# A change to a kernel

A Trainium2 kernel in raw Bass. Each change is traced through the code before it is run; then its result is given, and at the end why.

## The inputs

From the reference program:

~~~python
kernel_name = 'mk_recurrent_d1_jaxref_r8_073b31'
_drawn_inputs = setup_inputs
def setup_inputs(seed: int=0):
    np.random.seed(seed)
    _w = jnp.asarray
    def _L0_attn_setup():
        import jax, jax.numpy as jnp
        import numpy as np
        D_MODEL = 256
        NHEAD = 16
        LN_EPS = 1e-05
        key = jax.random.key(seed)
        ks = jax.random.split(key, 6)
        scale = 1.0 / np.sqrt(D_MODEL)
        return {'x': jax.random.normal(ks[0], (4, 512, D_MODEL), dtype=jnp.float32), 'Wq': jax.random.normal(ks[1], (D_MODEL, D_MODEL), dtype=jnp.float32) * scale, 'Wv': jax.random.normal(ks[2], (D_MODEL, D_MODEL), dtype=jnp.float32) * scale, 'Wg': jax.random.normal(ks[3], (D_MODEL, D_MODEL), dtype=jnp.float32) * scale, 'Wo': jax.random.normal(ks[4], (D_MODEL, D_MODEL), dtype=jnp.float32) * scale, 'beta': jnp.full((NHEAD,), -0.2, dtype=jnp.float32), 'ln_g': jnp.ones((D_MODEL,), dtype=jnp.float32), 'ln_b': jnp.zeros((D_MODEL,), dtype=jnp.float32)}
    _L0_attn_in = _L0_attn_setup()
    def _L0_ffn_setup():
        import jax, jax.numpy as jnp
        import numpy as np
        NUM_EXPERTS = 8
        TOP_K = 2
        key = jax.random.key(seed)
        ks = jax.random.split(key, 5)
        B, L, D, H = (2, 256, 256, 512)
        return {'layer_input': jax.random.normal(ks[0], (B, L, D), jnp.float32), 'router_weight': jax.random.normal(ks[1], (NUM_EXPERTS, D), jnp.float32) * 0.02, 'w_in': jax.random.normal(ks[2], (NUM_EXPERTS, 2 * H, D), jnp.float32) * 0.02, 'w_out': jax.random.normal(ks[3], (NUM_EXPERTS, D, H), jnp.float32) * 0.02, 'bias': jax.random.normal(ks[4], (D,), jnp.float32) * 0.02}
    _L0_ffn_in = _L0_ffn_setup()
    _d = {'L0_attn_x': _L0_attn_in['x'], 'L0_attn_Wq': _L0_attn_in['Wq'], 'L0_attn_Wv': _L0_attn_in['Wv'], 'L0_attn_Wg': _L0_attn_in['Wg'], 'L0_attn_Wo': _L0_attn_in['Wo'], 'L0_attn_beta': _L0_attn_in['beta'], 'L0_attn_ln_g': _L0_attn_in['ln_g'], 'L0_attn_ln_b': _L0_attn_in['ln_b'], 'L0_ffn_router_weight': _L0_ffn_in['router_weight'], 'L0_ffn_w_in': _L0_ffn_in['w_in'], 'L0_ffn_w_out': _L0_ffn_in['w_out'], 'L0_ffn_bias': _L0_ffn_in['bias']}
    _x0 = _d['L0_attn_x']
    _d['L0_attn_x'] = jax.random.normal(jax.random.fold_in(jax.random.key(seed), 1), (8, 512, 256), dtype=_x0.dtype)
    del _x0
    return _d
def setup_inputs(seed=0):
    import zlib
    import numpy as np
    out = dict(_drawn_inputs(seed))
    spreads = {'L0_attn_beta': (-0.20000000298023224, 0.6),
     'L0_attn_ln_g': (1.0, 0.6),
     'L0_attn_ln_b': (0.0, 0.8)}
    factors = {'L0_attn_Wq': 6.976,
     'L0_attn_Wv': 6.883,
     'L0_attn_Wg': 7.312,
     'L0_attn_Wo': 6.877,
     'L0_ffn_router_weight': 8.0,
     'L0_ffn_w_in': 8.0,
     'L0_ffn_w_out': 8.0,
     'L0_ffn_bias': 37.82}
    for name, (base, spread) in spreads.items():
        noise = np.random.default_rng([zlib.crc32(name.encode()), seed]).standard_normal(out[name].shape)
        drawn = base * np.exp(spread * noise) if base else spread * noise
        out[name] = jnp.asarray(drawn.astype(out[name].dtype))
    for name, factor in factors.items():
        out[name] = (out[name] * factor).astype(out[name].dtype)
    return out
~~~

## The kernel

This version passes the check below. Parts that the changes do not touch are left out, as marked.

~~~python
from contextlib import ExitStack
import numpy as np
import concourse.bass as bass
from concourse import mybir
F32, F16, I32 = mybir.dt.float32, mybir.dt.float16, mybir.dt.int32
ALU, ACT, AX = mybir.AluOpType, mybir.ActivationFunctionType, mybir.AxisListType
P = 128
B, S, D = 8, 512, 256
T = B * S
NT = T // P
KD = D // P
TPC = S // P
CH = B
NH = 16
E, HID, TOPK = 8, 512, 2
KH = HID // P
BLOCK = 256
SB = BLOCK // P
PAIRS = TOPK * T // BLOCK
SINGLES = E - 1
BLOCKS = PAIRS + SINGLES
UNIT_ROWS = P
LIST = PAIRS + E
REGION = T + BLOCK
SLOTS = E * REGION + BLOCK
META = 4
ROW = D + META
EW = KD * 2 * HID + KH * D
W_CHUNKS = CH - 2
PIECES = 4
PIECE = E * EW // (W_CHUNKS * PIECES)
STAGES = 4
X_EARLY = 7
AHEAD = 4
GROUPS = 2
GT = NT // GROUPS
GC = CH // GROUPS
WSCALE = 16.0
EPS = 1e-5
MASKED = -3.0e38
ROWS_OUT = T + P
N_SCATTERS = TOPK * NT
SCATTERS_FIRST = 14
SCATTERS_EACH = 8
def repeat(eng, peeled, end, stride, body):
    for i in range(0, peeled, stride):
        body(i)
    with eng.Fori(peeled, end - stride + 1, stride) as i:
        body(i)
def units(b):
    return SB if not isinstance(b, int) or b < PAIRS else 1
def scatters_before(b, i):
    if not isinstance(b, int):
        return b if i == 0 else b - 1
    return sum(units(a) for a in range(i, b, 2))
def scatters_other(b, i):
    if not isinstance(b, int):
        return b if i == 0 else b + 1
    return sum(units(a) for a in range(1 - i, b, 2))
def build(nc, x, wq, wv, wg, wo, beta, ln_g, ln_b, router, w_exp, bias, out):
    ctx = ExitStack()
    with ctx:
        def sb(name, shape, dt=F32):
            return ctx.enter_context(nc.sbuf_tensor(name, shape, dt))
        def sem(name):
            return ctx.enter_context(nc.semaphore(name))
        slots_dram = nc.dram_tensor("slots_dram", (SLOTS, ROW), F32).ap()
        y_dram = nc.dram_tensor("y_dram", (ROWS_OUT, D), F32).ap()
        w_raw = sb("w_raw", [P, E * EW])
        w_hi = w_raw[:, 0:E * EW // 2].bitcast(F16)
        w_lo = w_raw[:, E * EW // 2:E * EW].bitcast(F16)
        xst = w_raw[:, E * EW - NT * D:E * EW].rearrange("p (t d) -> p t d", d=D)
        rows_raw = sb("rows_raw", [P, NT * ROW])
        rows = rows_raw[:, :].rearrange("p (t r) -> p t r", r=ROW)
        xs_raw = sb("xs_raw", [P, NT * D])
        xnT = xs_raw[:, :].bitcast(F16).rearrange("p (c q n) -> p c q n", c=CH, q=2 * KD)
        s_all = xs_raw[:, :].rearrange("p (t d) -> p t d", d=D)
        WORK = 5 * KD * S + STAGES * PIECE
        work = sb("work", [P, WORK])
        at = [0]
        def part(raw, words):
            at[0] += words
            return raw[:, at[0] - words:at[0]]
        def recurrence_buffers(raw):
            n = KD * S
            return (part(raw, n).rearrange("p (m n) -> p m n", m=KD),
                    part(raw, n).rearrange("p (m n) -> p m n", m=KD),
                    part(raw, n // 2).bitcast(F16).rearrange("p (m n) -> p m n", m=KD),
                    part(raw, n // 2).bitcast(F16).rearrange("p (m n) -> p m n", m=KD))
        z = part(work, KD * S).rearrange("p (j d) -> p j d", d=D)
        gate = part(work, KD * S).rearrange("p (m n) -> p m n", m=KD)
        x_early = work[:, at[0]:WORK].rearrange("p (t d) -> p t d", d=D)
        early_buffers = recurrence_buffers(work)
        wst = part(work, STAGES * PIECE).rearrange("p (s n) -> p s n", s=STAGES)
        assert at[0] == WORK and X_EARLY * TPC * D == WORK - 2 * KD * S
        wat_st = work[:, 0:4 * KD * D].rearrange("p (a k d) -> p a k d", a=4, k=KD)
        at[0] = 0
        slot_in = [part(rows_raw, SB * ROW).rearrange("p (s r) -> p s r", r=ROW) for _ in range(2)]
        xT = [part(rows_raw, KD * BLOCK).bitcast(F16).rearrange("p (q n) -> p q n", q=2 * KD)
              for _ in range(2)]
        sil = [part(rows_raw, 2 * BLOCK).rearrange("p (m n) -> p m n", m=2) for _ in range(2)]
# ... lines 102 to 115 left out
        at[0] = 0
        res = [part(w_raw, TPC * D).rearrange("p (t d) -> p t d", t=TPC) for _ in range(CH)]
        x_late = part(w_raw, (CH - X_EARLY) * TPC * D).rearrange("p (t d) -> p t d", d=D)
        assert at[0] <= E * EW
        def x_of(c):
            return (x_early[:, c * TPC:(c + 1) * TPC, :] if c < X_EARLY else
                    x_late[:, (c - X_EARLY) * TPC:(c - X_EARLY + 1) * TPC, :])
        at[0] = (E - 3) * EW // 2
        def routing(shape, dims, dt=F32, words=None):
            a = part(w_raw, (words or int(np.prod(shape))))
            a = a.bitcast(dt) if dt is not F32 else a
            return a.rearrange(f"p ({' '.join(dims)}) -> p {' '.join(dims)}", **dict(zip(dims, shape)))
# ... lines 128 to 152 left out
        rt = sb("rt", [P, KD, 2, E], F16)
        ident32 = sb("ident32", [P, P])
        fill32 = sb("fill32", [P, ROW])
        cols = sb("cols", [P, 4, KD])
        neg_half = sb("neg_half", [P, TPC])
        spare = sb("spare", [P, 7])
        bn = [sb(f"bn{i}", [P, TPC, 6]) for i in range(AHEAD)]
        mv = [sb(f"mv{i}", [P, TPC, 2]) for i in range(AHEAD)]
        stat = [sb(f"stat{i}", [P, 3, TPC]) for i in range(AHEAD)]
        pad_row = sb("pad_row", [1, E], I32)
        blk_e = sb("blk_e", [P, BLOCKS])
        blk_off = sb("blk_off", [1, BLOCKS], I32)
        blk_row = sb("blk_row", [1, BLOCKS], I32)
        pos_i = [sb(f"pos_i{c}", [P, NT], I32) for c in range(TOPK)]
        bankA, bankB, bankC, bankD = [
            ctx.enter_context(nc.psum_tensor(f"bank{n}", [P, 2, 512], F32)) for n in "ABCD"]
        AB = [bankA, bankB]
        logits_ps = bankD[:, 0, 0:NT * E].rearrange("p (t e) -> p t e", t=NT)
        rank_ps = bankD[:, 1, 0:E * NT].rearrange("p (g e t) -> p g e t", g=GROUPS, e=E)
        total_ps = bankD[:, 1, E * NT:2 * E * NT].rearrange("p (g e t) -> p g e t", g=GROUPS, e=E)
        slots_ps = [bankD[:, i, :].rearrange("p (k n) -> p k n", k=KD) for i in range(2)]
        def gt_ps(i):
            return AB[i][:, 0, :].rearrange("p (m n) -> p m n", m=KH)
        def flat(a):
            return a.rearrange("p m n -> p (m n)")
        first_slots_ps = [bankB[:, i, :].rearrange("p (k n) -> p k n", k=KD) for i in range(2)]
        def slots_ps_of(b, i):
            return first_slots_ps[i] if isinstance(b, int) and b < 2 else slots_ps[i]
        x_loaded = [sem(f"x_loaded{i}") for i in range(2)]
        rt_loaded, wat_loaded, cols_loaded, y_started = map(
            sem, ("rt_loaded", "wat_loaded", "cols_loaded", "y_started"))
        wst_loaded = [sem(f"wst_loaded{i}") for i in range(STAGES)]
        consts, pool_step = sem("consts"), sem("pool_step")
        rt_hi, rt_split = sem("rt_hi"), sem("rt_split")
        lam_th, lam_ready = sem("lam_th"), sem("lam_ready")
        wat_hi_ready, wat_lo_ready = sem("wat_hi_ready"), sem("wat_lo_ready")
        bn_done, x_var, x_rstd, x_norm = map(sem, ("bn_done", "x_var", "x_rstd", "x_norm"))
        xt_ps, xt_hi_ready, xt_lo_ready = map(sem, ("xt_ps", "xt_hi_ready", "xt_lo_ready"))
        logits_done, route_step, chosen_ready, ranks_done = map(
            sem, ("logits_done", "route_step", "chosen_ready", "ranks_done"))
        tops_ready, th_ready, routed = map(sem, ("tops_ready", "th_ready", "routed"))
        blocks_ready, rows_scattered, pads_filled = map(
            sem, ("blocks_ready", "rows_scattered", "pads_filled"))
        v_ps, q_ps, g_ps, yt_ps, zt_ps, o_ps = map(
            sem, ("v_ps", "q_ps", "g_ps", "yt_ps", "zt_ps", "o_ps"))
        states_ready, prod_ready, ybn_done, y_var, y_rstd, z_ready = map(
            sem, ("states_ready", "prod_ready", "ybn_done", "y_var", "y_rstd", "z_ready"))
        w_ready, gate_ready, p_ready, p_hi_ready, p_lo_ready, s_ready = map(
            sem, ("w_ready", "gate_ready", "p_ready", "p_hi_ready", "p_lo_ready", "s_ready"))
        w_hi_ready, w_lo_ready = sem("w_hi_ready"), sem("w_lo_ready")
        x_early_loaded, x_late_loaded = sem("x_early_loaded"), sem("x_late_loaded")
        slot_loaded = [sem(f"slot_loaded{i}") for i in range(2)]
        slot_t_ps, slot_hi_ready, slot_lo_ready, h_ps, y_ps, y_sb = map(
            sem, ("slot_t_ps", "slot_hi_ready", "slot_lo_ready", "h_ps", "y_ps", "y_sb"))
        sil_ready, g_ready, g_hi_ready, g_split = map(
            sem, ("sil_ready", "g_ready", "g_hi_ready", "g_split"))
        one_h_ps, one_sil, one_g, one_gt_ps, one_g_hi, one_split = map(
            sem, ("one_h_ps", "one_sil", "one_g", "one_gt_ps", "one_g_hi", "one_split"))
        meta_ready, one_meta_loaded, one_meta_ready, dest_ready = map(
            sem, ("meta_ready", "one_meta_loaded", "one_meta_ready", "dest_ready"))
        y_scattered = [sem(f"y_scattered{i}") for i in range(2)]
        y_loaded = [sem(f"y_loaded{c}") for c in range(CH)]
        moe_silu, gated, dve_added = map(sem, ("moe_silu", "gated", "dve_added"))
        stored = sem("stored")
        x_v = x.rearrange("(t p) d -> p t d", p=P)
        out_v = out.rearrange("(t p) d -> p t d", p=P)
        y_v = y_dram.rearrange("(t p) d -> p t d", p=P)
        slots_v = slots_dram.rearrange("(n p) r -> p n r", p=P)
        w_exp_v = w_exp.rearrange("p (n w) -> p n w", w=PIECE)
        block = ctx.enter_context(nc.Block())
        @block.sync
        def _(sp):
            def load_x(g):
                for i in range(2):
                    if not isinstance(g, int) or g >= 2:
                        sp.wait_ge(x_loaded[i], g * 8)
                    sp.dma_start(xst[:, bass.ds(g * TPC + i * TPC, TPC), :],
                                 x_v[:, bass.ds(g * TPC + i * TPC, TPC), :]).then_inc(x_loaded[i], 16)
            repeat(sp, 2, CH, 2, load_x)
            def load_w(c):
                for i in range(PIECES):
                    if not isinstance(c, int) or c * PIECES + i >= STAGES:
                        sp.wait_ge(w_lo_ready, c * PIECES + (i + 1 - STAGES))
                    sp.dma_start(wst[:, i % STAGES, :], w_exp_v[:, bass.ds(c * PIECES + i, 1), :].rearrange(
                        "p a w -> p (a w)")).then_inc(wst_loaded[i % STAGES], 16)
            for c in range(3):
                load_w(c)
            sp.wait_ge(blocks_ready, 1)
            no_tokens = fill32[:, :].unsqueeze(1).to_broadcast([P, SB, ROW])
            sp.dma_start(slots_v[:, E * REGION // P:, :], no_tokens).then_inc(pads_filled, 16)
            for e in range(E):
                row = sp.value_load(pad_row[0:1, e:e + 1], min_val=0, max_val=SLOTS - BLOCK)
                sp.dma_start(slots_dram[bass.ds(row, BLOCK), :].rearrange("(s p) r -> p s r", p=P),
                             no_tokens).then_inc(pads_filled, 16)
            with sp.Fori(3, W_CHUNKS) as c:
                load_w(c)
            for t in range(0, NT, 2 * TPC):
                sp.dma_start(y_v[:, t:t + 2 * TPC, :], bias.unsqueeze(1).to_broadcast([P, 2 * TPC, D]))\
                  .then_inc(y_started, 16)
            sp.dma_start(y_v[:, NT, :], bias).then_inc(y_started, 16)
            sp.wait_ge(pads_filled, 16 * (E + 1))
            sp.wait_ge(rows_scattered, 16 * N_SCATTERS)
            def load_slots(b, i):
                if not isinstance(b, int) or b >= 2:
                    sp.wait_ge(slot_t_ps, b - 1)
                if not isinstance(b, int) or 2 <= b < PAIRS + 2:
                    sp.wait_ge(meta_ready, b - 1)
                row = sp.value_load(blk_row[0:1, bass.ds(b, 1)], min_val=0, max_val=E * REGION // P)
                sp.dma_start(slot_in[i][:, 0:units(b), :], slots_v[:, bass.ds(row, units(b)), :])\
                  .then_inc(slot_loaded[i], 16)
            def two(b):
                load_slots(b, 0)
                load_slots(b + 1, 1)
                for c in range(b - 2, min(b, X_EARLY)) if isinstance(b, int) and b >= 2 else ():
                    if c == 0:
                        sp.wait_ge(w_lo_ready, W_CHUNKS * PIECES)
                        sp.wait_ge(o_ps, CH)
                    tiles = slice(c * TPC, (c + 1) * TPC)
                    sp.dma_start(x_early[:, tiles, :], x_v[:, tiles, :]).then_inc(x_early_loaded, 16)
                if isinstance(b, int) and b == X_EARLY + 1:
                    for n in range(SINGLES):
                        row = sp.value_load(blk_row[0:1, PAIRS + n:PAIRS + n + 1], min_val=0,
                                            max_val=E * REGION // P)
                        sp.dma_start(one_in[:, n:n + 1, :], slots_v[:, bass.ds(row, 1), D:ROW])\
                          .then_inc(one_meta_loaded, 16)
            repeat(sp, X_EARLY + 3, PAIRS, 2, two)
            for b in range(PAIRS, BLOCKS):
                load_slots(b, b % 2)
            sp.wait_ge(y_ps, BLOCKS)
            sp.dma_start(x_late, x_v[:, X_EARLY * TPC:, :]).then_inc(x_late_loaded, 16)
            for i in range(2):
                sp.wait_ge(y_scattered[i], 16 * scatters_before(BLOCKS, i))
            for c in range(CH):
                sp.dma_start(res[c], y_v[:, c * TPC:(c + 1) * TPC, :]).then_inc(y_loaded[c], 16)
            for c in range(CH):
                sp.wait_ge(dve_added, c + 1)
                sp.dma_start(out_v[:, c * TPC:(c + 1) * TPC, :], res[c]).then_inc(stored, 16)
            sp.wait_ge(stored, 16 * CH)
        @block.gpsimd
        def _(pool):
            n = [0]
            def step(ins):
                n[0] += 1
                ins.then_inc(pool_step, 1)
                pool.wait_ge(pool_step, n[0])
            step(pool.memset(fill32[:, :], 0.0))
            step(pool.iota(fill32[:, D + META - 1:D + META], [[1, 1]], base=T, channel_multiplier=1,
                           allow_small_or_imprecise_dtypes=True))
            pool.nop().then_inc(consts, 1)
            pool.memset(neg_half[:, :], -0.5)
            pool.memset(spare[:, :], 0.0)
            pool.memset(ident32[:, :], 0.0)
            pool.memset(not_before[:, :], -1.0)
            step(pool.memset(ones16[:, :], 1.0))
            pool.affine_select(out=ident32[:, :], in_=ident32[:, :], compare_op=ALU.not_equal, fill=1.0,
                               base=0, pattern=[[-1, P]], channel_multiplier=1)
            step(pool.affine_select(out=not_before[:, :], in_=not_before[:, :], compare_op=ALU.is_ge, fill=0.0,
                                    base=0, pattern=[[-1, P]], channel_multiplier=1))
            pool.nop().then_inc(consts, 1)
            def rstd(i, var_ready, count, out_ready):
                pool.wait_ge(var_ready, count)
                pool.tensor_scalar(stat[i][:, 2, :], mv[i][:, :, 0], -1.0, None, ALU.mult)
                step(pool.tensor_scalar(stat[i][:, 0, :], mv[i][:, :, 1], EPS, None, ALU.add))
                step(pool.tensor_tensor(stat[i][:, 1, :], stat[i][:, 0, :], neg_half[:, :], ALU.pow))
                pool.tensor_tensor(stat[i][:, 2, :], stat[i][:, 2, :], stat[i][:, 1, :],
                                   ALU.mult).then_inc(out_ready, 1)
            for g in range(AHEAD - 1):
                rstd(g, x_var, g + 1, x_rstd)
            pool.iota(e_of[:, :, :], [[0, NT], [1, E]], base=0, channel_multiplier=0,
                      allow_small_or_imprecise_dtypes=True)
            pool.iota(tok_row[:, :], [[P, NT]], base=0, channel_multiplier=1,
                      allow_small_or_imprecise_dtypes=True)
            for a, pairs, odds in ((pair_of, (0, [[1, PAIRS]]), (PAIRS, [[1, E // 2], [0, 2]])),
                                   (odd_of, (SINGLES, [[1, PAIRS]]), (0, [[1, E]])),
                                   (unit_of, (0, [[SB, PAIRS]]), (SB * PAIRS, [[1, E]]))):
                for part_of, (first, pattern) in ((a[:, 0:PAIRS], pairs), (a[:, PAIRS:LIST], odds)):
                    pool.iota(part_of, pattern, base=first, channel_multiplier=0,
                              allow_small_or_imprecise_dtypes=True)
            step(pool.memset(n_pair[:, E:E + 1], 0.0))
            pool.iota(region[:, :], [[REGION, E]], base=0, channel_multiplier=0,
                      allow_small_or_imprecise_dtypes=True)
            step(pool.memset(seg[:, :, :], 1.0))
            step(pool.memset(seg[:, :, 0:1], 0.0))
            pool.nop().then_inc(consts, 1)
            for g in range(AHEAD - 1, CH):
                if g >= AHEAD:
                    pool.wait_ge(x_norm, g + 1 - AHEAD)
                rstd(g % AHEAD, x_var, g + 1, x_rstd)
            scatters = [(pos_i[k][:, t:t + 1], rows[:, t, :]) for t in range(NT) for k in range(TOPK)]
            def scatter(first, end):
                for a in range(first, end):
                    slot, row = scatters[a]
                    if a % (TOPK * GT) == 0:
                        pool.wait_ge(routed, a // (TOPK * GT) + 1)
                    pool.indirect_dma_start(
                        out=slots_dram, out_offset=bass.IndirectOffsetOnAxis(slot, 0),
                        in_=row, in_offset=None,
                        bounds_check=SLOTS - 1, oob_is_err=False).then_inc(rows_scattered, 16)
            done = SCATTERS_FIRST
            scatter(0, done)
            for c in range(CH):
# ... lines 354 to 364 left out
                e_b = blk_e[:, bass.ds(b, 1)].to_broadcast([P, SB])
                pool.tensor_tensor(is_first[i][:, :], slot_in[i][:, :, D], e_b, ALU.subtract)\
                    .then_inc(pool_step, 1)
                pool.wait_ge(pool_step, b * 3 + n_meta + 1)
                pool.tensor_tensor(spare[:, i:i + 1], spare[:, 6:7], spare[:, 6:7], ALU.add)
                pool.tensor_scalar(is_first[i][:, :], is_first[i][:, :], 0.0, None, ALU.is_equal)\
                    .then_inc(pool_step, 1)
                pool.wait_ge(pool_step, b * 3 + n_meta + 2)
                pool.tensor_tensor(gate_c[i][:, :], slot_in[i][:, :, D + 1], is_first[i][:, :], ALU.mult)\
                    .then_inc(pool_step, 1)
                pool.wait_ge(pool_step, b * 3 + n_meta + 3)
                pool.tensor_tensor(gate_c[i][:, :], gate_c[i][:, :], slot_in[i][:, :, D + 2], ALU.add)
                pool.tensor_copy(dest_f[i][:, :], slot_in[i][:, :, D + 3]).then_inc(meta_ready, 1)
            def meta_ones():
                pool.wait_ge(one_meta_loaded, 16 * SINGLES)
                before = n_meta + 3 * PAIRS
                pool.tensor_tensor(one_first, one_in[:, :, 0], blk_e[:, PAIRS:BLOCKS], ALU.subtract)\
                    .then_inc(pool_step, 1)
                pool.wait_ge(pool_step, before + 1)
                pool.tensor_scalar(one_first, one_first, 0.0, None, ALU.is_equal).then_inc(pool_step, 1)
                pool.wait_ge(pool_step, before + 2)
                pool.tensor_tensor(one_gate, one_in[:, :, 1], one_first, ALU.mult).then_inc(pool_step, 1)
                pool.wait_ge(pool_step, before + 3)
                pool.tensor_tensor(one_gate, one_gate, one_in[:, :, 2], ALU.add)
                pool.tensor_copy(one_dest, one_in[:, :, 3]).then_inc(one_meta_ready, 1)
            def scatter_y(b, i, first=False):
                ones = isinstance(b, int) and b >= PAIRS
                pool.wait_ge(y_sb, b + 1)
                if first:
                    pool.wait_ge(y_started, 16 * (NT // (2 * TPC) + 1))
                else:
                    pool.wait_ge(y_scattered[1 - i], 16 * scatters_other(b, i))
                if ones:
                    behind = one_spare[:, b - PAIRS:b - PAIRS + 1]
                    pool.tensor_tensor(behind, spare[:, 6:7], spare[:, 6:7], ALU.add)
                else:
                    pool.wait_ge(meta_ready, b + 1)
                    if not isinstance(b, int) or b >= 2:
                        pool.wait_ge(y_scattered[i], 16 * scatters_before(b, i))
                    pool.tensor_tensor(spare[:, 2 + i:3 + i], spare[:, 6:7], spare[:, 6:7], ALU.add)
                    pool.tensor_copy(dest[i][:, :], dest_f[i][:, :]).then_inc(dest_ready, 1)
                    pool.wait_ge(dest_ready, b + 1)
                    pool.tensor_tensor(behind_cast[:, i:i + 1], spare[:, 6:7], spare[:, 6:7], ALU.add)
                for s in range(units(b)):
                    to = one_dest[:, b - PAIRS:b - PAIRS + 1] if ones else dest[i][:, s:s + 1]
                    pool.indirect_dma_start(
                        out=y_dram, out_offset=bass.IndirectOffsetOnAxis(to, 0),
                        in_=ys[i][:, s, :], in_offset=None, bounds_check=ROWS_OUT - 1,
                        oob_is_err=True, compute_op=ALU.add).then_inc(y_scattered[i], 16)
            pool.wait_ge(rows_scattered, 16 * N_SCATTERS)
            meta(0, 0, True)
            meta(1, 1, True)
            scatter_y(0, 0, True)
            with pool.Fori(2, PAIRS - 1, 2) as b:
                meta(b, 0, False)
                scatter_y(b - 1, 1)
                meta(b + 1, 1, False)
                scatter_y(b, 0)
            meta_ones()
            scatter_y(PAIRS - 1, 1)
            pool.wait_ge(one_meta_ready, 1)
            for b in range(PAIRS, BLOCKS):
                scatter_y(b, b % 2)
        @block.scalar
        def _(act):
            act.dma_start(rt_st[:, :, :], router).then_inc(rt_loaded, 16)
            for n, a in enumerate((wq, wv, wg, wo)):
                act.dma_start(wat_st[:, n, :, :], a.rearrange("(k p) d -> p k d", p=P))\
                   .then_inc(wat_loaded, 16)
            for n, a in enumerate((beta, ln_g, ln_b)):
                act.dma_start(cols[:, n, :], a).then_inc(cols_loaded, 16)
            act.wait_ge(consts, 2)
            act.activation(spare[:, 3:4], spare[:, 2:3], ACT.Silu)
            act.wait_ge(rt_loaded, 16)
            act.activation(rt[:, :, 0, :], rt_st[:, :, :], ACT.Copy, scale=WSCALE).then_inc(rt_hi, 1)
            def norm_x(g):
                i = g % AHEAD
                act.wait_ge(x_rstd, g + 1)
                for j in range(g * TPC, (g + 1) * TPC):
                    last = act.activation(rows[:, j, 0:D], xst[:, j, :], ACT.Identity,
                                          bias=stat[i][:, 2, j % TPC:j % TPC + 1],
                                          scale=stat[i][:, 1, j % TPC:j % TPC + 1])
                last.then_inc(x_norm, 1)
            def high_xt(g, i):
                act.wait_ge(xt_ps, g + 1)
                act.activation(xnT[:, g, 0:KD, :], AB[i][:, :, :], ACT.Copy).then_inc(xt_hi_ready, 1)
            def route_gates(g):
                tiles = slice(g * GT, (g + 1) * GT)
                act.wait_ge(tops_ready, g + 1)
                act.activation(th[:, tiles], th[:, tiles], ACT.Tanh, scale=0.5 / WSCALE).then_inc(th_ready, 1)
            norm_x(0)
            act.wait_ge(cols_loaded, 48)
            act.activation(cols[:, 3, :], cols[:, 0, :], ACT.Tanh, scale=0.5).then_inc(lam_th, 1)
            for g in range(1, CH):
                norm_x(g)
                high_xt(g - 1, 1 - g % 2)
                if g == GC + 1:
                    act.wait_ge(wat_loaded, 64)
                    act.activation(wat_hi[:, :, :, :], wat_st, ACT.Copy, scale=WSCALE)\
                       .then_inc(wat_hi_ready, 1)
                if g == GC + 2:
                    route_gates(0)
            high_xt(CH - 1, 1)
            route_gates(1)
            def affine(c, buffers=early_buffers):
                _, w, _, _ = buffers
                act.wait_ge(zt_ps, c)
                if not isinstance(c, int) or c >= 2:
                    act.wait_ge(p_lo_ready, KD * (c - 1))
                for m in range(KD):
                    act.activation(w[:, m, :], bankD[:, m, :], ACT.Identity, bias=cols[:, 2, m:m + 1],
                                   scale=cols[:, 1, m:m + 1]).then_inc(w_ready, 1)
            def split_p(c, buffers=early_buffers):
                _, w, p_hi, _ = buffers
                if not isinstance(c, int) or c >= 2:
                    act.wait_ge(o_ps, c - 1)
                for m in range(KD):
                    act.wait_ge(p_ready, KD * (c - 1) + m + 1)
                    act.activation(p_hi[:, m, :], w[:, m, :], ACT.Copy).then_inc(p_hi_ready, 1)
            def convert_w(c, i):
                act.wait_ge(wst_loaded[i % STAGES], c * (PIECES // STAGES * 16) + (i // STAGES * 16 + 16))
                act.activation(w_hi[:, bass.ds((c * PIECES + i) * PIECE, PIECE)], wst[:, i % STAGES, :],
                               ACT.Copy, scale=WSCALE).then_inc(w_hi_ready, 1)
            def keep_s(c):
                act.wait_ge(o_ps, c)
                act.activation(s_all[:, bass.ds(c * TPC - TPC, TPC), :].rearrange("p t d -> p (t d)"),
                               bankC[:, :, :].rearrange("p a b -> p (a b)"), ACT.Copy,
                               scale=1.0 / WSCALE).then_inc(s_ready, 1)
# ... lines 493 to 517 left out
            def high_slots(b, i, first):
                act.wait_ge(slot_t_ps, b + 1)
                if isinstance(b, int) and b >= PAIRS + 2:
                    act.wait_ge(one_h_ps, b - PAIRS - 1)
                elif not first:
                    act.wait_ge(h_ps, b * 2 - 2)
                n = units(b) * P
                act.activation(xT[i][:, 0:KD, 0:n], slots_ps_of(b, i)[:, :, 0:n], ACT.Copy)\
                   .then_inc(slot_hi_ready, 1)
            def half(b, i, j, before):
                n = units(b) * P
                act.wait_ge(h_ps, b * 2 + j + 1)
                if before >= 1:
                    act.wait_ge(g_ready, b * 2 - 1 + j)
                act.activation(sil[j][:, :, 0:n], AB[j][:, :, 0:n], ACT.Silu,
                               scale=1.0 / WSCALE).then_inc(sil_ready, 1)
                act.wait_ge(g_ready, b * 2 + j + 1)
                if before >= 2:
                    act.wait_ge(y_ps, b - 1)
                act.activation(g_hi[i][:, 2 * j:2 * j + 2, 0:n], g32[j][:, :, 0:n], ACT.Copy)\
                   .then_inc(g_hi_ready, 1)
            def halves(b, i, before, last=False):
                half(b, i, 0, before)
                if not last:
                    high_slots(b + 1, 1 - i, before == 0)
                half(b, i, 1, before)
# ... lines 544 to 572 left out
            for c in range(CH):
                act.wait_ge(y_loaded[c], 16)
                act.activation(res[c], res[c], ACT.Silu).then_inc(moe_silu, 1)
        @block.vector
        def _(dve):
            n = [0]
            def step(ins):
                n[0] += 1
                ins.then_inc(route_step, 1)
                dve.wait_ge(route_step, n[0])
# ... lines 583 to 596 left out
            def low_xt(g, i):
                dve.wait_ge(xt_hi_ready, g + 1)
                dve.tensor_tensor(xnT[:, g, KD:2 * KD, :], AB[i][:, :, :], xnT[:, g, 0:KD, :],
                                  ALU.subtract).then_inc(xt_lo_ready, 1)
# ... lines 601 to 610 left out
            def choose(g):
                tiles = slice(g * GT, (g + 1) * GT)
                def by_token(a):
                    return a[:, tiles].unsqueeze(2).to_broadcast([P, GT, E])
                lg_g, lg2_g = logits_ps[:, tiles, :], lg2[:, tiles, :]
                cand_g, e_g = cand[:, tiles, :], e_of[:, tiles, :]
                dve.wait_ge(logits_done, (g + 1) * GC)
                dve.wait_ge(consts, 3)
                for c, src in enumerate((lg_g, lg2_g)):
                    step(dve.tensor_reduce(top[c][:, tiles], src, AX.X, ALU.max))
                    step(dve.tensor_tensor(cand_g, src, by_token(top[c]), ALU.is_equal))
                    step(dve.scalar_tensor_tensor(cand_g, cand_g, -16.0, e_g, ALU.mult, ALU.add))
                    step(dve.tensor_reduce(least[c][:, tiles], cand_g, AX.X, ALU.min))
                    step(dve.tensor_tensor(oh[c][:, tiles, :], cand_g, by_token(least[c]), ALU.is_equal))
                    if c == 0:
                        step(dve.scalar_tensor_tensor(lg2_g, oh[0][:, tiles, :], MASKED, lg_g,
                                                      ALU.mult, ALU.add))
                dve.tensor_tensor(chosen[:, g, :, :].rearrange("p e t -> p t e"), oh[0][:, tiles, :],
                                  oh[1][:, tiles, :], ALU.add).then_inc(chosen_ready, 1)
                dve.tensor_tensor(th[:, tiles], top[0][:, tiles], top[1][:, tiles], ALU.subtract)\
                   .then_inc(tops_ready, 1)
            def count(g):
                run_g, slot_g = run[:, g, :, :], slot_of[:, g, :, :]
                flat = "p e t -> p (e t)"
                dve.wait_ge(ranks_done, g + 1)
                step(dve.tensor_tensor_scan(run_g.rearrange(flat), seg[:, :, :].rearrange(flat),
                                            total_ps[:, g, :, :].rearrange(flat), 0.0, ALU.mult, ALU.add))
                step(dve.tensor_tensor(slot_g, run_g, rank_ps[:, g, :, :], ALU.add))
            def place(g):
                tiles = slice(g * GT, (g + 1) * GT)
                slot_g, cand_g = slot_of[:, g, :, :], cand[:, tiles, :]
                start = region if g == 0 else base
                step(dve.tensor_tensor(slot_g, slot_g, start[:, :].unsqueeze(2).to_broadcast([P, E, GT]),
                                       ALU.add))
                for c in range(TOPK):
                    step(dve.tensor_tensor(cand_g, oh[c][:, tiles, :], slot_g.rearrange("p e t -> p t e"),
                                           ALU.mult))
                    step(dve.tensor_reduce(pos[c][:, tiles], cand_g, AX.X, ALU.add))
                    dve.tensor_copy(pos_i[c][:, tiles], pos[c][:, tiles])
                dve.tensor_copy(rows[:, tiles, D], least[0][:, tiles])
                dve.tensor_copy(rows[:, tiles, D + 3], tok_row[:, tiles])
                dve.wait_ge(th_ready, g + 1)
                dve.tensor_scalar(rows[:, tiles, D + 1], th[:, tiles], 1.0 / WSCALE, None, ALU.mult)
                dve.tensor_scalar(rows[:, tiles, D + 2], th[:, tiles], -0.5 / WSCALE, 0.5 / WSCALE,
                                  ALU.mult, ALU.add).then_inc(routed, 1)
                if g == 0:
# ... lines 657 to 687 left out
                def each_block(a):
                    return a.unsqueeze(1).to_broadcast(by_block)
                def each_expert(a):
                    return a.unsqueeze(2).to_broadcast(by_block)
# ... lines 692 to 772 left out
            def times_gate(c):
                _, w, _, _ = early_buffers
                for m in range(KD):
                    dve.wait_ge(w_ready, KD * (c - 1) + m + 1)
                    if m == 0:
                        dve.wait_ge(gate_ready, c)
                    dve.tensor_tensor(w[:, m, :], w[:, m, :], gate[:, m, :], ALU.mult).then_inc(p_ready, 1)
            def low_p(c):
                _, w, p_hi, p_lo = early_buffers
                for m in range(KD):
                    dve.wait_ge(p_hi_ready, KD * (c - 1) + m + 1)
                    dve.tensor_tensor(p_lo[:, m, :], w[:, m, :], p_hi[:, m, :], ALU.subtract)\
                       .then_inc(p_lo_ready, 1)
# ... lines 786 to 791 left out
            def low_slots(b, i):
                dve.wait_ge(slot_hi_ready, b + 1)
                n = units(b) * P
                dve.tensor_tensor(xT[i][:, KD:2 * KD, 0:n], slots_ps_of(b, i)[:, :, 0:n],
                                  xT[i][:, 0:KD, 0:n], ALU.subtract).then_inc(slot_lo_ready, 1)
            def half(b, i, j):
                n = units(b) * P
                dve.wait_ge(sil_ready, b * 2 + j + 1)
                dve.scalar_tensor_tensor(g32[j][:, :, 0:n], sil[j][:, :, 0:n], 1.0 / WSCALE,
                                         AB[j][:, :, BLOCK:BLOCK + n],
                                         ALU.mult, ALU.mult).then_inc(g_ready, 1)
                dve.wait_ge(g_hi_ready, b * 2 + j + 1)
                dve.tensor_tensor(g_lo[i][:, 2 * j:2 * j + 2, 0:n], g32[j][:, :, 0:n],
                                  g_hi[i][:, 2 * j:2 * j + 2, 0:n], ALU.subtract).then_inc(g_split, 1)
            def gate_y(b, i, first):
                dve.wait_ge(y_ps, b + 1)
                ones = isinstance(b, int) and b >= PAIRS
                if ones:
                    dve.wait_ge(one_meta_ready, 1)
                else:
                    dve.wait_ge(meta_ready, b + 1)
                if not first:
                    dve.wait_ge(y_scattered[i], 16 * scatters_before(b, i))
                gates = one_gate[:, b - PAIRS:b - PAIRS + 1] if ones else gate_c[i]
                for s in range(units(b)):
                    last = dve.tensor_scalar(ys[i][:, s, :], bankC[:, i, s * D:s * D + D],
                                             gates[:, s:s + 1], None, ALU.mult)
                last.then_inc(y_sb, 1)
            def halves(b, i, last=False):
                half(b, i, 0)
                if not last:
                    low_slots(b + 1, 1 - i)
                half(b, i, 1)
            low_slots(0, 0)
            low_slots(1, 1)
            half(0, 0, 0)
            times_gate(CH)
            half(0, 0, 1)
            low_p(CH)
            halves(1, 1)
            gate_y(0, 0, True)
            with dve.Fori(2, PAIRS - 3, 2) as b:
                halves(b, 0)
                gate_y(b - 1, 1, False)
                halves(b + 1, 1)
                gate_y(b, 0, False)
            for b in range(PAIRS - 2, PAIRS):
                halves(b, b % 2)
                gate_y(b - 1, (b - 1) % 2, False)
            for n in range(SINGLES):
                b, i = PAIRS + n, (PAIRS + n) % 2
                dve.wait_ge(one_sil, n + 1)
                if n >= 2:
                    dve.wait_ge(one_gt_ps, n - 1)
                dve.scalar_tensor_tensor(flat(g32[i]), flat(sil[i]), 1.0 / WSCALE, AB[i][:, 1, :],
                                         ALU.mult, ALU.mult).then_inc(one_g, 1)
                if n < SINGLES - 1:
                    low_slots(b + 1, 1 - i)
                gate_y(b - 1, 1 - i, False)
                dve.wait_ge(one_g_hi, n + 1)
                dve.tensor_tensor(g_lo[i][:, :, 0:P], gt_ps(i), g_hi[i][:, :, 0:P], ALU.subtract)\
                   .then_inc(one_split, 1)
            gate_y(BLOCKS - 1, (BLOCKS - 1) % 2, False)
            def finish(c):
                dve.wait_ge(moe_silu, c + 1)
                dve.wait_ge(s_ready, CH)
                dve.tensor_tensor(res[c], res[c], s_all[:, c * TPC:(c + 1) * TPC, :], ALU.mult)\
                   .then_inc(gated, 1)
            def add_x(c):
                dve.wait_ge(gated, c + 1)
                dve.wait_ge(x_early_loaded, 16 * X_EARLY)
                dve.wait_ge(x_late_loaded, 16)
                dve.tensor_tensor(res[c], res[c], x_of(c), ALU.add).then_inc(dve_added, 1)
            for c in range(CH):
                finish(c)
                if c >= 1:
                    add_x(c - 1)
            add_x(CH - 1)
        @block.tensor
        def _(pe):
            def three(out_ap, pairs, hi_l, lo_l, hi_r, lo_r):
                todo = [(a(k), b(k)) for k in pairs for a, b in ((hi_l, hi_r), (hi_l, lo_r), (lo_l, hi_r))]
                for n, (lhsT, rhs) in enumerate(todo):
                    last = pe.matmul(out_ap, lhsT, rhs, start=(n == 0), stop=(n == len(todo) - 1))
                return last
            pe.wait_ge(consts, 2)
            def transpose_x(g, i):
                pe.wait_ge(x_norm, g + 1)
                if g >= 2:
                    pe.wait_ge(xt_lo_ready, g - 1)
                for j in range(TPC):
                    for k in range(KD):
                        last = pe.transpose(AB[i][:, k, j * P:j * P + P],
                                            rows[:, g * TPC + j, k * P:k * P + P], ident32[:, :])
                last.then_inc(xt_ps, 1)
            def route_x(g):
                pe.wait_ge(xt_lo_ready, g + 1)
                for j in range(TPC):
                    for q in range(2 * KD):
                        for h in range(2):
                            last = pe.matmul(logits_ps[:, g * TPC + j, :], xnT[:, g, q, j * P:j * P + P],
                                             rt[:, q % KD, h, :], start=(q == 0 and h == 0),
                                             stop=(q == 2 * KD - 1 and h == 1))
                return last
            def count_ranks(g):
                pe.wait_ge(chosen_ready, g + 1)
                chosen_g = chosen[:, g, :, :].rearrange("p e t -> p (e t)")
                pe.matmul(rank_ps[:, g, :, :].rearrange("p e t -> p (e t)"), not_before[:, :], chosen_g,
                          start=True, stop=True)
                pe.matmul(total_ps[:, g, :, :].rearrange("p e t -> p (e t)"), ones16[:, :], chosen_g,
                          start=True, stop=True).then_inc(ranks_done, 1)
            def project_half(bank, a, c, m):
                return three(bank[:, m, :], range(KD),
                             lambda k: wat_hi[:, a, k, m * P:m * P + P],
                             lambda k: wat_lo[:, a, k, m * P:m * P + P],
                             lambda k: xnT[:, bass.ds(c, 1), k, :].rearrange("p a n -> p (a n)"),
                             lambda k: xnT[:, bass.ds(c, 1), KD + k, :].rearrange("p a n -> p (a n)"))
            def project(bank, a, c):
                project_half(bank, a, c, 0)
                return project_half(bank, a, c, 1)
            transpose_x(0, 0)
            pe.wait_ge(rt_split, 1)
            for g in range(1, CH - 1):
                transpose_x(g, g % 2)
                if g == GC + 1:
                    count_ranks(0)
                if g < CH - 2:
                    route_x(g - 1).then_inc(logits_done, 1)
            pe.wait_ge(wat_lo_ready, 1)
            project_half(bankC, 2, 0, 0)
            transpose_x(CH - 1, 1)
            project_half(bankC, 2, 0, 1).then_inc(g_ps, 1)
            for g in range(CH - 3, CH):
                route_x(g).then_inc(logits_done, 1)
            def transpose_z(c):
                pe.wait_ge(z_ready, c)
                for j in range(TPC):
                    for m in range(KD):
                        last = pe.transpose(bankD[:, m, j * P:j * P + P], z[:, j, m * P:m * P + P],
                                            ident32[:, :])
                last.then_inc(zt_ps, 1)
            def project_out(c):
                _, _, p_hi, p_lo = early_buffers
                pe.wait_ge(p_lo_ready, KD * c)
                for j in range(TPC):
                    last = three(bankC[:, j // 2, j % 2 * D:j % 2 * D + D], range(KD),
                                 lambda k: p_hi[:, k, j * P:j * P + P],
                                 lambda k: p_lo[:, k, j * P:j * P + P],
                                 lambda k: wat_hi[:, 3, k, :],
                                 lambda k: wat_lo[:, 3, k, :])
                last.then_inc(o_ps, 1)
# ... lines 943 to 972 left out
            def weights_at(b):
                return pe.value_load(blk_off[0:1, bass.ds(b, 1)], min_val=0, max_val=(E - 1) * EW)
            def transpose_slots(b, i, first):
                pe.wait_ge(slot_loaded[i], b * 8 + 16 if i == 0 else b * 8 + 8)
                if not first:
                    pe.wait_ge(slot_lo_ready, b - 1)
                for k in range(KD):
                    for s in range(units(b)):
                        last = pe.transpose(slots_ps_of(b, i)[:, k, s * P:s * P + P],
                                            slot_in[i][:, s, k * P:k * P + P], ident32[:, :])
                last.then_inc(slot_t_ps, 1)
            def hidden(b, i, j, off, first):
                if not first:
                    pe.wait_ge(g_ready, b * 2 - 1 + j)
                for m in (2 * j, 2 * j + 1):
                    for half in range(2):
                        col = half * HID + m * P
                        last = three(AB[j][:, m % 2, half * BLOCK:half * BLOCK + units(b) * P], range(KD),
                                     lambda k: w_hi[:, bass.ds(off + (k * 2 * HID + col), P)],
                                     lambda k: w_lo[:, bass.ds(off + (k * 2 * HID + col), P)],
                                     lambda k: xT[i][:, k, 0:units(b) * P],
                                     lambda k: xT[i][:, KD + k, 0:units(b) * P])
                last.then_inc(h_ps, 1)
# ... lines 996 to 1011 left out
            def one_block(b, i, last=False):
                off = weights_at(b)
                pe.wait_ge(slot_lo_ready, b + 1)
                hidden(b, i, 0, off, False)
                if not last:
                    transpose_slots(b + 1, 1 - i, False)
                hidden(b, i, 1, off, False)
                outputs(b - 1, 1 - i, weights_at(b - 1), False)
# ... lines 1020 to 1042 left out
            def row_hidden(n, i, off):
                if n < 2:
                    pe.wait_ge(g_ready, 2 * PAIRS - 1 + n)
                else:
                    pe.wait_ge(one_split, n - 1)
                for half in range(2):
                    last = three(AB[i][:, half, :], range(KD),
                                 lambda k: xT[i][:, k, 0:P],
                                 lambda k: xT[i][:, KD + k, 0:P],
                                 lambda k: w_hi[:, bass.ds(off + (k * 2 * HID + half * HID), HID)],
                                 lambda k: w_lo[:, bass.ds(off + (k * 2 * HID + half * HID), HID)])
                last.then_inc(one_h_ps, 1)
            def transpose_g(n, i):
                pe.wait_ge(one_g, n + 1)
                for k in range(KH):
                    last = pe.transpose(gt_ps(i)[:, k, :], flat(g32[i])[:, k * P:k * P + P], ident32[:, :])
                last.then_inc(one_gt_ps, 1)
# ... lines 1060 to 1072 left out
_OUT_SHAPE = (B, S, D)
def kernel(L0_attn_x, L0_attn_Wq, L0_attn_Wv, L0_attn_Wg, L0_attn_Wo, L0_attn_beta, L0_attn_ln_g,
# ... lines 1075 to 1077 left out
    def by_partition(a):
        return np.ascontiguousarray(a.reshape(KD, P, -1).transpose(1, 0, 2))
    def column(a):
        return np.ascontiguousarray(a.reshape(KD, P).T)
# ... lines 1082 to 1096 left out
    args = [nc.dram_tensor(k, v.shape, mybir.dt.from_np(v.dtype), kind="ExternalInput").ap()
            for k, v in arrays.items()]
    out = nc.dram_tensor("out", (T, D), F32, kind="ExternalOutput").ap()
# ... lines 1100 to 1103 left out
~~~

## The check

Each version is built for the chip and then run in the instruction-level simulator with its race detector on. The run must end, and the outputs must be finite and agree with the reference within bounds. A version can fail by a data race, a semaphore race, a deadlock, NaN or inf, wrong values, a read of memory that it has not written, or a refusal by the build. The simulator fills memory that was never written with NaN and refuses most reads of bytes that still belong to an earlier tile.

## Change 1, to the kernel above

~~~diff
--- before.py
+++ after.py
@@ -35,6 +35,7 @@
 GROUPS = 2
 GT = NT // GROUPS
 GC = CH // GROUPS
+ADDING = 3
 WSCALE = 16.0
 EPS = 1e-5
 MASKED = -3.0e38
@@ -213,7 +214,7 @@
         y_scattered = [sem(f"y_scattered{i}") for i in range(2)]
         y_loaded = [sem(f"y_loaded{c}") for c in range(CH)]
         moe_silu, gated, dve_added = map(sem, ("moe_silu", "gated", "dve_added"))
-        stored = sem("stored")
+        stored, x_placed = sem("stored"), sem("x_placed")
         x_v = x.rearrange("(t p) d -> p t d", p=P)
         out_v = out.rearrange("(t p) d -> p t d", p=P)
         y_v = y_dram.rearrange("(t p) d -> p t d", p=P)
@@ -278,14 +279,17 @@
             repeat(sp, X_EARLY + 3, PAIRS, 2, two)
             for b in range(PAIRS, BLOCKS):
                 load_slots(b, b % 2)
+            for c in range(ADDING):
+                tiles = slice(c * TPC, (c + 1) * TPC)
+                sp.dma_start(out_v[:, tiles, :], x_v[:, tiles, :]).then_inc(x_placed, 16)
             sp.wait_ge(y_ps, BLOCKS)
             sp.dma_start(x_late, x_v[:, X_EARLY * TPC:, :]).then_inc(x_late_loaded, 16)
             for i in range(2):
                 sp.wait_ge(y_scattered[i], 16 * scatters_before(BLOCKS, i))
             for c in range(CH):
                 sp.dma_start(res[c], y_v[:, c * TPC:(c + 1) * TPC, :]).then_inc(y_loaded[c], 16)
-            for c in range(CH):
-                sp.wait_ge(dve_added, c + 1)
+            for c in range(ADDING, CH):
+                sp.wait_ge(dve_added, c - ADDING + 1)
                 sp.dma_start(out_v[:, c * TPC:(c + 1) * TPC, :], res[c]).then_inc(stored, 16)
             sp.wait_ge(stored, 16 * CH)
         @block.gpsimd
@@ -425,6 +429,11 @@
             pool.wait_ge(one_meta_ready, 1)
             for b in range(PAIRS, BLOCKS):
                 scatter_y(b, b % 2)
+            pool.wait_ge(x_placed, 16 * ADDING)
+            for c in range(ADDING):
+                pool.wait_ge(gated, c + 1)
+                pool.dma_start(out_v[:, c * TPC:(c + 1) * TPC, :], res[c], accum_op=ALU.add)\
+                    .then_inc(stored, 16)
         @block.scalar
         def _(act):
             act.dma_start(rt_st[:, :, :], router).then_inc(rt_loaded, 16)
@@ -864,7 +873,7 @@
                 dve.tensor_tensor(res[c], res[c], x_of(c), ALU.add).then_inc(dve_added, 1)
             for c in range(CH):
                 finish(c)
-                if c >= 1:
+                if c >= ADDING + 1:
                     add_x(c - 1)
             add_x(CH - 1)
         @block.tensor
~~~

### Trace

1. The hunks in order.
 - New constant `ADDING = 3`.
 - New semaphore `x_placed` beside `stored`.
 - SP, after the last `load_slots`: three DRAM-to-DRAM copies of `x_v` into `out_v`, tiles 0–3, 4–7 and 8–11, each adding 16 to `x_placed`.
 - SP tail: the store loop runs c = 3..7 and waits on `dve_added` at `c - ADDING + 1`. The final wait on `stored` keeps `16 * CH`.
 - Pool tail: waits for `x_placed` 48, then for c = 0..2 waits on `gated` at c+1 and issues an accumulating DMA from `res[c]` into `out_v`, adding 16 to `stored`.
 - DVE tail: `add_x(c - 1)` runs only if `c >= ADDING + 1`.

2. The DVE loop by hand. Trips c = 0..3 issue only `finish(c)`. Trip c = 4 issues `finish(4)` and `add_x(3)`. Trips 5, 6 and 7 issue `add_x(4)`, `add_x(5)` and `add_x(6)`, and the closing line issues `add_x(7)`. Chunks 3..7 are added once each, so `dve_added` ends at 5, and chunks 0..2 never get a DVE add.

3. The SP store waits against that. c = 3 waits for 1, which is `add_x(3)`; c = 5 waits for 3, which is `add_x(5)`; c = 7 waits for 5, which is `add_x(7)`. Is any count off by one, so that a store leaves before its add? The DVE increments come from instructions in one in-order queue and each names the next chunk, so value n means chunk n+2 is added. The numbers match, and no wait asks for 6 or more.

4. The total of `stored`. SP adds 16 five times and Pool 16 three times: 128, and `sp.wait_ge(stored, 16 * CH)` asks for 128. Two queues now increment one semaphore in no fixed order. Could the wait be met by a different set of increments? 128 is the sum of all eight completions, so the only way to reach it is with every one landed. The Trainium skill's DMA page warns about intermediate values of a semaphore shared by several DMAs in flight; the only wait here is at the full total. No printed wait on `stored` can be met by a partial set of the SP and Pool increments.

5. `x_placed` has the same form. Three copies are in flight together, and the only wait is `pool.wait_ge(x_placed, 16 * ADDING)`, 48, the full total. No wait at 16 or 32 exists that could be met by parts of different copies.

6. Order of the base write and the accumulate. An accumulating DMA reads its destination and writes it later, so `out_v` tiles 0..11 must hold x beforehand. The writer is the SP copy; the accumulate is issued by Pool after 48, when all copies have landed. The accumulate therefore reads written bytes. Does another DMA touch those rows? SP stores begin at c = 3, tiles 12–31, which are disjoint rows of `out`. The three accumulates use tiles 0–3, 4–7 and 8–11, so no destination byte is shared between them and their lack of mutual order does not matter.

7. Source of the accumulate. `res[c]` is loaded from `y_v` (`y_loaded[c]`), passed through Silu on ACT (`moe_silu`), then multiplied on DVE with `.then_inc(gated, 1)` on the multiplying instruction itself. Pool waits for `gated` at 1, 2 and 3 for c = 0, 1 and 2, and `finish(c)` runs in that order. An increment on the producing instruction fires at its completion, so `gated` at c+1 covers the write of `res[c]`. Is `res[c]` for c < 3 written again afterwards? `add_x` for those chunks is gone, no SP store reads them, and the next writer does not exist. The source is stable.

8. The removed adds and their waits. `add_x(0..2)` carried waits on `x_early_loaded` and `x_late_loaded`; does some later instruction rest on them? `add_x(3)` still performs both, at 112 and 16, before reading `x_of(3)` in `x_early`. Chunk 7 reads `x_late` through the same waits. The early loads of chunks 0..2 still happen, are now unread, and still count towards 112. `finish(c)` waits for `moe_silu` and `s_ready` itself, so nothing relied on the skipped adds.

9. Deadlock. Pool reaches the new lines after all `scatter_y` calls, so no scatter waits for them. SP issues the copies with no wait of their own, after `load_slots` for b = 44... to check that number: PAIRS = 2·4096/256 = 32 and SINGLES = 7, so the last is b = 38. SP then waits on `y_ps` and `y_scattered`, which come from PE and from Pool instructions ahead of the new Pool waits. SP next loads `res`, ACT applies Silu, DVE raises `gated`, and Pool proceeds. DVE does not wait for Pool's new DMAs, and SP waits for them only in its last line. The chain has no cycle.

10. The early SP copies. They write `out`, which no earlier instruction touches in the printed lines, and read the input `x`, which is only read elsewhere. The `y_ps` wait formerly stood directly after `load_slots`; it still precedes the `x_late` load, so the reuse of `w_raw` is guarded as it was written.

11. Legality. The plain copy is F32 to F32 in DRAM on SP, needing no cast: `xst`, an F32 buffer, is filled from the same `x_v` by the same queue. Accumulating DMA must go through SWDGE, by the Trainium skill's DMA page, and the new one is on `pool`. Its destination is DRAM and names each element once. Shapes: `out_v[:, c*TPC:(c+1)*TPC, :]` is [128, 4, 256] and `res[c]` is [128, 4, 256], both F32, and dim 0 carries the SBUF partitions. Runs are 256 elements, 1 KiB, so about 512 per DMA over 16 engines, 32 each. The keyword here is `accum_op` while the indirect form uses `compute_op`; the printed code has no other plain accumulating DMA to compare with, so a small uncertainty of spelling remains.

12. Values. For chunks 0..2 the output is x plus silu(y)·s, added in the DMA; for chunks 3..7 it is the same sum on DVE. The addition is fp32 with two addends, so no difference beyond rounding order arises.

13. Weighing. No access is left unordered and no count disagrees. The riskiest access is the Pool read-modify-write of `out_v` for chunks 0..2, closed by `pool.wait_ge(x_placed, 16 * ADDING)` on the base and `pool.wait_ge(gated, c + 1)` on the source. The remaining doubt is a builder refusal of the new DMA form or of a semaphore fed by both queues. The forecast is that the version passes.

Verdict before the run: it passes the check (chance of passing: 86 in 100).

### Result

The version failed with a semaphore race.

~~~text
SemaphoreRace: SP (I-732) increments semaphore 192:stored from 48 to 64 and is not ordered after Pool (I-6191)'s wait for it >= 48, which can be met by Pool (I-1295) (incremented it to 16), Pool (I-1297) (incremented it to 32), Pool (I-1299) (incremented it to 48) and also by Pool (I-1297) (incremented it to 32), Pool (I-1299) (incremented it to 48) and this update: on hardware the wait may pass after either.
~~~

## Trying a fix

Pool's three accumulating DMAs raise `stored` to 16, 32 and 48 in the message, and Pool I-6191 waits for 48. No printed Pool line waits on `stored`; the likely source is a closing wait that the kernel text does not show, counting only Pool's own 16 * ADDING. SP I-732, one of the five stores of c = 3..7, adds 16 to the same semaphore. Nothing orders it after that wait or after Pool's three increments, so 32 and 48 from Pool plus one SP store also satisfy 48 while an accumulate is still in flight. The line at fault is Pool's `.then_inc(stored, 16)`. Pool's completions need a semaphore that no other queue raises, and SP must still end after all eight DMAs. Ordering the stores behind the accumulates would only serialize disjoint rows. `x_placed` has one issuing engine.

~~~diff
--- before.py
+++ after.py
@@ -215,5 +215,5 @@
         y_loaded = [sem(f"y_loaded{c}") for c in range(CH)]
         moe_silu, gated, dve_added = map(sem, ("moe_silu", "gated", "dve_added"))
-        stored, x_placed = sem("stored"), sem("x_placed")
+        stored, x_placed, x_summed = map(sem, ("stored", "x_placed", "x_summed"))
         x_v = x.rearrange("(t p) d -> p t d", p=P)
         out_v = out.rearrange("(t p) d -> p t d", p=P)
@@ -292,5 +292,6 @@
                 sp.wait_ge(dve_added, c - ADDING + 1)
                 sp.dma_start(out_v[:, c * TPC:(c + 1) * TPC, :], res[c]).then_inc(stored, 16)
-            sp.wait_ge(stored, 16 * CH)
+            sp.wait_ge(stored, 16 * (CH - ADDING))
+            sp.wait_ge(x_summed, 16 * ADDING)
         @block.gpsimd
         def _(pool):
@@ -434,5 +435,5 @@
                 pool.wait_ge(gated, c + 1)
                 pool.dma_start(out_v[:, c * TPC:(c + 1) * TPC, :], res[c], accum_op=ALU.add)\
-                    .then_inc(stored, 16)
+                    .then_inc(x_summed, 16)
         @block.scalar
         def _(act):
~~~

`x_summed` reaches 48 from Pool's three DMAs alone, and `stored` reaches 80 from SP's five alone, so every wait on either is for a full total of one queue. SP's two closing waits still cover all eight final writes of `out`. The new risks are one more semaphore and a fault that the race hid, such as a data race on `out` or wrong accumulated values. The order through `x_placed` and `gated` makes those unlikely. Chance of passing: 90 in 100.

The patched version passed the check.

The run confirms that a separate semaphore for Pool's accumulates satisfies the check; the patched version was not run on a chip. The patch cures the fault, since 48 now takes all three accumulates, and it gives up no overlap. Where Pool's wait comes from stays a guess. "would only serialize disjoint rows" is false: that order would also have put SP's increments after the ones counted.

## Why change 1 failed

The rule behind the message: a wait must not be one that different increments can meet, unless the uncounted ones are ordered after the wait or after the increments that it counts. Before the change these lines were protected because SP alone raised `stored`, and its one wait was for the full total.

On a chip (not run), SP's `sp.wait_ge(stored, 16 * CH)` asked for the sum of all eight completions, so all output would have landed before SP ended. What the unprinted Pool wait protects is unknown, so harm beyond that is unclear.

The trace in hindsight. Step 4 went wrong. It saw that "Two queues now increment one semaphore in no fixed order" and closed with "the only wait here is at the full total". It assumed that the printed waits were all the waits on `stored`. The forecast in step 13 rests on that assumption.

The printed code gave a sign. The completion semaphores of its printed DMAs, such as `rows_scattered`, `y_scattered`, `pads_filled` and the old `stored`, were each fed by one engine's queue. The change made `stored` the exception. The DMA page's warning about DMAs in flight sharing a semaphore was cited and then set aside.

Step 11's doubt about `accum_op` is settled by the patched version, which keeps it. The sums in steps 2, 3 and 8 recount correctly. Step 9's stray "b = 44" is wrong; the last block is 38, as it then says.

To carry over. When a change moves some DMAs of a group to another issuing engine, give them their own completion semaphore. A final wait at the full total does not clear a shared semaphore if another wait can be met by increments that it does not count and that are not so ordered, even a wait that the kernel text does not show.
